# A change to a kernel

A Trainium2 kernel in raw Bass. Each change is traced through the code before it is run; then its result is given, and at the end why.

## The inputs

From the reference program:

~~~python
kernel_name = 'mk_adaln_ffn_d2_seqx_r8_230b3b'
~~~

The reference program's inputs, by name, type and shape:

~~~text
x: float32 [8, 256, 128]
itok_B_0_2: int32 [8]
itok_B_0_8: int32 [8]
L0_cond_W1: float32 [128, 32]
L0_cond_b1: float32 [32]
L0_cond_v: float32 [32]
L0_ffn_gate_weight: float32 [8, 128]
L0_ffn_w1: float32 [8, 512, 128]
L0_ffn_b1: float32 [8, 512]
L0_ffn_w2: float32 [8, 128, 512]
L0_ffn_b2: float32 [8, 128]
L1_cond_W1: float32 [10, 128, 32]
L1_cond_b1: float32 [10, 32]
L1_cond_W2: float32 [10, 32, 128]
L1_cond_b2: float32 [10, 128]
L1_cond_gamma: float32 [10, 128]
L1_cond_beta: float32 [10, 128]
L1_ffn_gate_w: float32 [128, 8]
L1_ffn_w1: float32 [8, 128, 512]
L1_ffn_b1: float32 [8, 512]
L1_ffn_w2: float32 [8, 512, 128]
L1_ffn_b2: float32 [8, 128]
L1_ffn_gamma: float32 [128]
L1_ffn_beta: float32 [128]
~~~

## The kernel

This version passes the check below. Parts that the changes do not touch are left out, as marked.

~~~python
import numpy as np
import concourse.bass as bass
from concourse import mybir
from contextlib import ExitStack
F32 = mybir.dt.float32
F32R = mybir.dt.float32r
BF16 = mybir.dt.bfloat16
F16 = mybir.dt.float16
I32 = mybir.dt.int32
U32 = mybir.dt.uint32
ACT = mybir.ActivationFunctionType
ALU = mybir.AluOpType
AX = mybir.AxisListType
B, S, D, E, H, A = 8, 256, 128, 8, 512, 32
N = B * S
NT = N // 128
# ... lines 17 to 19 left out
BIG = 1.0e30
# ... lines 21 to 32 left out
AT = {
# ... lines 34 to 66 left out
    "add": 1.5,
# ... lines 68 to 104 left out
    out += [(0, e, 3, e) for e in range(4, 8)]
    out += [(0, e, 3, e) for e in range(4)]
    out += [(1, e, 3, None) for e in range(E)]
    return out
KEPT = 1.8
W16 = 3.7
WARM = [52, 14, 10, 62]
SHARE, SHARE0, SHARE1 = 0.75, 1.0, 1.0
def build_adaln_ffn(nc, t, out):
    STEPS = step_order()
    NS0 = 32
    US = 4 * NS0
    UD = US + 2 * NTL
    UNITS = [("dense", s, c) for s in range(NS0) for c in range(4)]
    UNITS += [("tile", i, h) for i in range(NTL) for h in range(2)]
    UNITS += [("dense", s, c) for s in range(NS0, NS0 + E) for c in range(4)]
    SPL0 = [c for c in range(4) if c not in FULL[0]]
    NF = len(FULL[0])
    NU = len(UNITS)
    def unit0(s):
        return 4 * s if s < NS0 else UD + 4 * (s - NS0)
    RES = [("dense", s) for s in range(NS0)] + [("tile", i) for i in range(NTL)] + [("dense", s) for s in range(NS0, NS0 + E)]
    res_of = {x: q for q, x in enumerate(RES)}
    def last_unit(q):
        kind, v = RES[q]
        return unit0(v) + 3 if kind == "dense" else US + 2 * v + 1
    with ExitStack() as ctx:
        def sb(name, shape, dt=F32):
            return ctx.enter_context(nc.sbuf_tensor(name, shape, dt))
        def sem(name):
            return ctx.enter_context(nc.semaphore(name))
        scr = [nc.dram_tensor(f"gates{i}", [NT, E, 128], F32, kind="Internal").ap() for i in range(2)]
        acc = sb("acc", [128, N])
        first = sb("first", [128, E * 1024])
        w16 = first[:, :].bitcast(F16)
        ysv = first[:, 0:ND * 512].rearrange("p (s n) -> p s n", n=512)
        attn = first[:, 0:512]
        xtm = first[:, N:N + NT * (D + 1)].rearrange("p (t d) -> p t d", t=NT)
        f1 = N + NT * (D + 1)
        ETa = first[:, f1:f1 + 8 * S].rearrange("p (k s) -> p k s", k=4)
        ident = sb("ident", [128, 128])
        identb = sb("identb", [128, 128], BF16)
# ... lines 147 to 153 stand in the diff
        b1c, vc, vm = cst[:, 0:1], cst[:, 1:2], cst[:, 2:2 + 2 * B]
        vz = sb("vz", [128, 2 * B])
# ... lines 156 to 162 stand in the diff
        suf = first[0:B, f0 + 2 * S + 2:f0 + 3 * S + 4]
        cl = first[0:B, f0 + 3 * S + 4:f0 + 4 * S + 4]
        mrow = first[0:B, f0 + 4 * S + 4:f0 + 5 * S + 4]
        scol = sb("scol", [128, NT])
        rr = sb("rr", [128, 2, 2, 2])
        Gs = sb("Gs", [128, NGS, 512])
        ptm = Gs[:, 0, :].rearrange("p (k n) -> p k n", k=2)
        pT = Gs[:, 1, :].rearrange("p (k n) -> p k n", k=2)
        def ET(b):
            return ETa[:, b, :] if b < 4 else Gs[:, b - 2, :]
        gw0 = sb("gw0", [D, E])
        gw1 = sb("gw1", [D, E])
        L32 = sb("L32", [128, NT * E])
        L2 = sb("L2", [128, NT * E])
        junk = sb("junk", [128, 3, NT * E], BF16)
        G0 = sb("G0", [128, NT * E])
        cnt3 = sb("cnt3", [128, 2, 4], BF16)
        bis = sb("bis", [128, 8])
        bisj = sb("bisj", [128, 4])
        inc_i = sb("inc_i", [128, 1], I32)
        cur_i = sb("cur_i", [128, 2], I32)
        cand = sb("cand", [128, 4], I32)
        bitc = sb("bitc", [128, 16 * 3], I32)
        gT0 = sb("gT0", [128, 128])
        b1f = [sb(f"b1f{i}", [128, 4 * E]) for i in range(2)]
        b2f = sb("b2f", [E, D])
        b2T = [sb(f"b2T{i}", [D, E]) for i in range(2)]
        xh = sb("xh", [128, 2, N // 2], F16)
        xl = sb("xl", [128, 2, N // 2], F16)
        hr = sb("hr", [128, B * 128 + 2 * S], F32R)
        selr = hr[:, 0:B * 128]
        mh = hr[:, B * 128:B * 128 + S]
        ml = hr[:, B * 128 + S:B * 128 + 2 * S]
        xbh = sb("xbh", [128, 512], F16)
        xbl = sb("xbl", [128, 512], F16)
        ident16 = sb("ident16", [128, 128], F16)
        h16 = sb("h16", [128, NH, 512], F16)
        l16 = sb("l16", [128, NH, 512], F16)
        scx = nc.dram_tensor("sorted_in", [E * CAP + TS, 2 * D], F16, kind="Internal").ap()
        scy = nc.dram_tensor("sorted_out", [NTL * TS, D], F32, kind="Internal").ap()
        xs = sb("xs", [128, TA, 2 * D], F16)
# ... lines 204 to 264 left out
        bank = [ctx.enter_context(nc.psum_tensor(f"bank{i}", [128, 512], F32)) for i in range(8)]
        ld = {}
        def load_sem(name):
            ld[name] = sem("ld_" + name)
            return ld[name]
# ... lines 270 to 280 left out
        s_ws = sem("s_ws")
        s_wh = sem("s_wh")
        s_wv = sem("s_wv")
        s_w16h = sem("s_w16h")
        s_w16 = sem("s_w16")
        s_w2b = [sem(f"s_w2b{e}") for e in range(E)]
        s_w2f = sem("s_w2f")
        t_rk = sem("t_rk")
        t_ix = sem("t_ix")
        t_pl = sem("t_pl")
        t_te = sem("t_te")
        t_z = sem("t_z")
        t_zm = sem("t_zm")
        t_sc = sem("t_sc")
        t_xr = [sem(f"t_xr{i}") for i in range(NX)]
        t_tr = sem("t_tr")
        t_xl = sem("t_xl")
        t_fg = sem("t_fg")
        t_yo = sem("t_yo")
        t_ys = [sem(f"t_ys{i}") for i in range(2)]
        t_yg = [sem(f"t_yg{i}") for i in range(TA)]
        t_mo1 = sem("t_mo1")
        t_mo = sem("t_mo")
        t_moe = sem("t_moe")
        s_raw = [sem(f"s_raw{i}") for i in range(2)]
        s_G = [sem(f"s_G{i}") for i in range(NGS)]
        s_scr = sem("s_scr0")
        s_scr1 = [sem(f"s_scr1_{g}") for g in range(NG)]
        s_gtb = [sem(f"s_gtb{i}") for i in range(GA)]
        s_out = sem("s_out")
        p_at = sem("p_at")
        p_th = sem("p_th")
        p_sc = sem("p_sc")
        p_v = sem("p_v")
        p_m = sem("p_m")
        p_col = sem("p_col")
        p_pm = sem("p_pm")
        p_ex = sem("p_ex")
        p_po = sem("p_po")
        p_no = sem("p_no")
        p_tr = sem("p_tr")
        p_ev = sem("p_ev")
# ... lines 323 to 328 stand in the diff
        b_sum = sem("b_sum")
        b_upd = sem("b_upd")
        b_g = sem("b_g")
        b_gt = sem("b_gt")
        b_ev = sem("b_ev")
        m_h = sem("m_h")
        m_hs = sem("m_hs")
        m_xa = sem("m_xa")
        m_mv = sem("m_mv")
        m_rs = sem("m_rs")
        m_n1 = sem("m_n1")
        m_u = sem("m_u")
        m_xh = sem("m_xh")
        m_xs = sem("m_xs")
        m_oh = sem("m_oh")
        m_x2 = sem("m_x2")
        m_mv2 = sem("m_mv2")
        m_rs2 = sem("m_rs2")
        m_n2 = sem("m_n2")
        m_x2T = sem("m_x2T")
        m_nT = sem("m_nT")
        m_xn = sem("m_xn")
        m_sp = sem("m_sp")
        m_lg = sem("m_lg")
        m_d = sem("m_d")
        m_e = sem("m_e")
        m_dd = sem("m_dd")
        m_cw = sem("m_cw")
        m_cT = sem("m_cT")
        m_cE = sem("m_cE")
        m_one = sem("m_one")
        chain = {"dve": [sem("c_dve"), 0], "pool": [sem("c_pool"), 0], "act": [sem("c_act"), 0]}
        def link(eng, who, ins):
            c = chain[who]
            c[1] += 1
            ins.then_inc(c[0], 1)
            eng.wait_ge(c[0], c[1])
        Q = {k: [] for k in ("pe", "act", "dve", "pool", "sp")}
        def at(q, pos, fn):
            Q[q].append((pos, len(Q[q]), fn))
        def spread(q, who, pos, step, parts):
            reached = {}
# ... lines 371 to 464 left out
        def misc_bank(eng, key):
# ... lines 466 to 468 left out
            return bank[i]
        regs = {}
        def tile_number(eng, name, i):
# ... lines 472 to 474 left out
            if (name, i) not in regs:
# ... lines 476 to 479 left out
                for m, r in enumerate(held):
                    regs[(name, i + m)] = eng.snap(r, donate=True, min_val=0, max_val=top)
            return regs[(name, i)]
        def expert_weights(r, off):
            return w16[:, off:off + (E - 1) * 2048 + 128][:, bass.ds(r, 128)]
        def pe_m1(u):
            kind, v, c = UNITS[u]
            o = bank[u % 4]
# ... lines 488 to 535 left out
        def pe_m2(u):
            kind, v, c = UNITS[u]
            q = res_of[(kind, v)]
            o = bank[4 + q % 2]
# ... lines 540 to 584 left out
        def act_gelu(u):
            kind, v, c = UNITS[u]
            def fn(act):
# ... lines 588 to 594 left out
                if kind == "tile":
                    for k in range(2):
                        last = act.activation(h32[:, u % NH, k * TS:k * TS + TS], bank[u % 4][:, k * TS:k * TS + TS],
                                              ACT.Gelu, bias=b1f[1][:, 2 * c + k:2 * c + k + 4 * (E - 1) + 1][:, bass.ds(r, 1)],
# ... lines 599 to 602 left out
                act.activation(h32[:, u % NH, :], bank[u % 4][:, :],
                               ACT.Gelu if layer else ACT.Gelu_apprx_tanh,
                               bias=b1f[layer][:, e * 4 + c:e * 4 + c + 1],
                               scale=1.0 / (WS * XS) if layer else 1.0 / (WS * XP)).then_inc(s_g, 1)
            return fn
        def hi_part(q, u):
            def fn(eng):
# ... lines 610 to 612 left out
                if q == "act":
                    eng.activation(dst, h32[:, u % NH, :], ACT.Copy, scale=HS).then_inc(s_hia, 1)
# ... lines 615 to 617 left out
        def lo_part(u):
            def fn(dve):
# ... lines 620 to 624 left out
                dve.scalar_tensor_tensor(l16[:, slot(u), :], h32[:, u % NH, :], HS, h16[:, slot(u), :],
                                         ALU.mult, ALU.subtract).then_inc(s_lo, 1)
# ... lines 627 to 638 left out
        def keep(s):
            def fn(act):
                act.wait_ge(s_m2, 4 * s + 4)
                act.activation(ysv[:, s, :], bank[4 + s % 2][:, :], ACT.Copy).then_inc(s_ysv, 1)
# ... lines 643 to 645 left out
        def gated(i, v):
            def fn(dve):
# ... lines 648 to 655 left out
                else:
                    q = res_of[("dense", v)]
                    dve.wait_ge(s_m2, last_unit(q) + 1)
                    src = bank[4 + q % 2][:, :]
                layer, e, _, _ = STEPS[v]
                dve.scalar_tensor_tensor(o, src, b2T[layer][:, e:e + 1], Gs[:, j % NGS, :], ALU.add, ALU.mult)\
                    .then_inc(s_tmp, 1)
            return fn
        def copied(i, kind, v):
            def fn(act):
                if i >= NTMP:
                    act.wait_ge(s_acc, i - NTMP + 1)
                if kind == "moe":
                    act.wait_ge(t_moe, 4 * v + 4)
                    src = bank[mb[("moe", v)][0]]
                else:
                    act.wait_ge(m_x2T, v + 1)
                    src = bank[mb[("x2T", v)][0]]
                act.activation(tmp[:, i % NTMP, :], src[:, :], ACT.Copy).then_inc(s_tma, 1)
            return fn
        def add(i, kind, v):
            g = group_of(kind, v)
            def fn(eng):
# ... lines 679 to 684 left out
                eng.tensor_tensor(a, a, tmp[:, i % NTMP, :], ALU.add).then_inc(s_acc, 1)
            return fn
        for i, (pos, kind, v) in enumerate(terms):
# ... lines 688 to 691 left out
            if i + 1 in done0.values():
                at("dve", pos + 0.05, add(i, kind, v))
            else:
                at("pool", pos + AT["add"], add(i, kind, v))
        def load_gates(j):
# ... lines 697 to 699 left out
            def fn(sp):
# ... lines 701 to 707 left out
                sp.dma_start(Gs[:, j % NGS, :].rearrange("q (t p) -> q t p", t=4),
                             src.to_broadcast([128, 4, 128])).then_inc(s_G[j % NGS], 16)
# ... lines 710 to 741 left out
        def scale_w(k):
            def fn(eng):
                eng.wait_ge(s_raw[k % 2], loaded(k))
                raw = wraw[:, k % 2, :]
                if k == 0:
                    eng.activation(raw, raw, ACT.Copy, scale=WS).then_inc(s_ws, 1)
# ... lines 748 to 753 left out
        def high_w(k):
            raw = wraw[:, k % 2, :]
            w2r, w2h, _ = w2_parts(k)
            def by_act(act):
                act.wait_ge(s_ws, k + 1)
                act.activation(wh[:, k, :], raw[:, 0:512], ACT.Copy)
                act.activation(w2h, w2r, ACT.Copy).then_inc(s_wh, 1)
# ... lines 761 to 765 left out
        def low_w(k):
            raw = wraw[:, k % 2, :]
            w2r, w2h, w2l = w2_parts(k)
            def fn(pool):
                pool.wait_ge(s_wh, k + 1)
                pool.tensor_tensor(wl[:, k, :], raw[:, 0:512], wh[:, k, :], ALU.subtract).then_inc(s_w, 1)
                if NF:
                    pool.tensor_scalar(w2[:, k, 0:NF * 128], raw[:, 512:512 + NF * 128], HS, None, ALU.mult)
                pool.tensor_tensor(w2l, w2r, w2h, ALU.subtract).then_inc(s_wv, 1)
            return fn
        last_kept = max(where[("y", s)] for s in range(ND))
        def w16_high(k):
            e = ORDER16[k - NL]
            def fn(act):
                act.wait_ge(s_raw[k % 2], loaded(k))
                act.wait_ge(*in_tmp(last_kept))
                act.activation(w16[:, e * 2048:e * 2048 + 1024], wraw[:, k % 2, :], ACT.Copy, scale=WS).then_inc(s_w16h, 1)
            return fn
        def w16_low(k):
            e = ORDER16[k - NL]
            def fn(dve):
                dve.wait_ge(s_w16h, k - NL + 1)
                dve.scalar_tensor_tensor(w16[:, e * 2048 + 1024:e * 2048 + 2048], wraw[:, k % 2, :], WS,
                                         w16[:, e * 2048:e * 2048 + 1024], ALU.mult, ALU.subtract).then_inc(s_w16, 1)
            return fn
        for k in range(NL + E):
            if k < NL:
                at("act" if k == 0 else "pool", EX[0] - 0.5 if k == 0 else w_free(k) + 0.1, scale_w(k))
                at("act" if k == 0 else "pool", EX[0] - 0.4 if k == 0 else w_free(k) + 0.2, high_w(k))
                at("pool", w_free(k) + 0.3, low_w(k))
            else:
                at("act", w_pos(k) + AT["w16h"], w16_high(k))
                at("dve", w_pos(k) + AT["w16l"], w16_low(k))
            if k:
                at("sp", -60.0 + k if k < 2 else w_pos(k - 2) + AT["raw"], load_w(k))
        def load_w2b(e):
            def fn(sp):
                if e == 0:
                    sp.wait_ge(s_m2, US)
                raw = t["w_1"][:, e, 512:1024].rearrange("p (c n) -> p c n", c=4)[:, FULL[1][0]:4:2, :]
                sp.dma_start(w2[:, e, 0:256].rearrange("p (c n) -> p c n", c=2), raw).then_inc(s_w2b[e], 16)
            return fn
        def scale_w2b(e):
            def fn(pool):
                pool.wait_ge(s_w2b[e], 16)
                pool.tensor_scalar(w2[:, e, 0:256], w2[:, e, 0:256], WS * HS, None, ALU.mult).then_inc(s_w2f, 1)
            return fn
        for e in range(E):
            at("sp", US + 8.2 + 2.0 * e, load_w2b(e))
            at("pool", US + 14.2 + 2.0 * e, scale_w2b(e))
        for name in ("c0", "c1", "ids", "xtm", "bitc", "ident", "ty", "sel", "identb", "g0"):
# ... lines 817 to 845 stand in the diff
            act.dma_start(ids[:, :], t["ids"].rearrange("(a n) -> a n", a=1)).then_inc(ld["ids"], 16)
            act.dma_start(cst[:, :], t["cst"]).then_inc(ld["c1"], 16)
            load_x(act, 2)
            load_x(act, 3)
            act.dma_start(ty[:, :], t["ids"][0:B].rearrange("(n a) -> n a", a=1)).then_inc(ld["ty"], 16)
            act.dma_start(ident[:, :], t["ident"]).then_inc(ld["ident"], 16)
            act.dma_start(identb[:, :], t["identb"]).then_inc(ld["identb"], 16)
            act.dma_start(gw0[:, :], t["gw0"]).then_inc(ld["g0"], 16)
            act.dma_start(b1f[0][:, :], t["b1_0"]).then_inc(ld["g0"], 16)
        at("sp", -100, sp_loads)
        at("sp", -57.5, sp_loads2)
        at("act", -101, act_loads)
        for name in ("b2T0", "b2T1", "b2f1", "b1f1", "gw1", "fgr", "iota8", "sort", "lang"):
            load_sem(name)
        def sp_consts(sp):
            for i in range(2):
                sp.dma_start(b2T[i][:, :], t[f"b2T_{i}"]).then_inc(ld[f"b2T{i}"], 16)
            sp.dma_start(b2f[:, :], t["b2_1"]).then_inc(ld["b2f1"], 16)
            sp.dma_start(b1f[1][:, :], t["b1_1"]).then_inc(ld["b1f1"], 16)
            sp.dma_start(gw1[:, :], t["gw1"]).then_inc(ld["gw1"], 16)
            sp.dma_start(fgr[:, :], t["fgr"].to_broadcast([128, 2 * D])).then_inc(ld["fgr"], 16)
            sp.dma_start(iota8[:, :, :], t["iota8"]).then_inc(ld["iota8"], 16)
            sp.dma_start(triu[:, :], t["triu"]).then_inc(ld["sort"], 16)
            sp.dma_start(it256[:, :], t["it256"]).then_inc(ld["sort"], 16)
            sp.dma_start(region[:, :], t["region"]).then_inc(ld["sort"], 16)
        zr = scx.rearrange("(n p c) d -> n p (c d)", p=128, c=ZC)
        def sp_zero(i):
            def fn(sp):
                if i == 0:
                    sp.wait_ge(t_zm, 3)
                sp.dma_start(zr[i, :, :], zer[:, :].bitcast(F16)).then_inc(t_z, 16)
            return fn
        def sp_lang(b):
            def fn(sp):
                if b == 0:
                    sp.wait_ge(m_one, 3)
                r = sp.value_load(lid[0:1, b:b + 1], min_val=0, max_val=LANGS - 1)
                sp.dma_start(cw1[:, b, :], t["cw1"][bass.ds(r, 1), :, :].rearrange("a p c -> p (a c)")).then_inc(ld["lang"], 16)
                sp.dma_start(cb1[:, b:b + 1], t["cb1"][bass.ds(r, 1), :].rearrange("a p -> p a")).then_inc(ld["lang"], 16)
                sp.dma_start(cw2[0:A + 1, b, :], t["cw2"][bass.ds(r, 1), :, :].rearrange("a p c -> p (a c)"))\
                    .then_inc(ld["lang"], 16)
            return fn
        def sp_scales(sp):
            sp.wait_ge(p_no, B)
            for b in range(B):
                r = sp.value_load(lid[0:1, b:b + 1], min_val=0, max_val=LANGS - 1)
                sp.dma_start(gbc[:, b, :], t["gbc"][bass.ds(r, 1), :].to_broadcast([128, 2 * D])).then_inc(ld["lang"], 16)
        def behind(k):
            return w_pos(k - 2) + AT["raw"] + 0.1
        at("sp", behind(2), sp_consts)
        for i in range(NZ):
            at("sp", behind(3 + i // 5) + 0.1 * (i % 5), sp_zero(i))
        for b in range(B):
# ... lines 899 to 904 stand in the diff
        def pe_prologue(pe):
            pe.wait_ge(p_one, 1)
            warm(pe, WARM[0])
            pe.wait_ge(ld["c0"], 16)
            for g in range(NG):
                pe.wait_ge(ld[f"x{g}"], 16)
                last = pe.matmul(bank[0][g * A:g * A + A, :], w1c[:, :], acc[:, g * 512:g * 512 + 512], start=True, stop=True)
            last.then_inc(p_at, 1)
            warm(pe, WARM[1])
            pe.wait_ge(p_v, 1)
            pe.wait_ge(p_th, 1)
            for p in range(2):
                last = pe.matmul(bank[4][0:B, 0:S], vz[:, p * B:p * B + B], attn[:, p * S:p * S + S],
                                 start=(p == 0), stop=(p == 1))
            last.then_inc(p_sc, 1)
            warm(pe, WARM[2])
            pe.wait_ge(ld["ident"], 16)
            pe.wait_ge(p_row, 1)
            for l in range(2):
                last = pe.transpose(bank[5][:, l * B:l * B + B], rows[:, l * 128:l * 128 + 128], ident[0:B, 0:B])
            last.then_inc(p_sc, 1)
        def exponent(b):
            def fn(pe):
                if b == 0:
                    warm(pe, WARM[3])
# ... lines 930 to 936 stand in the diff
                    pe.wait_ge(p_ex, 2 * (b - 1))
                o = bank[EB[b]][:, :]
# ... lines 939 to 945 stand in the diff
                o = misc_bank(pe, ("po", b))
                if b == 0:
                    pe.wait_ge(ld["xtm"], 16)
                    pe.wait_ge(p_one, 2)
                pe.wait_ge(p_ex, 2 * b + 2)
                for j in range(2):
                    for l in range(2):
                        last = pe.matmul(o[:, j * 256:j * 256 + D + 1], ET(b)[:, l * S + j * 128:l * S + j * 128 + 128],
                                         xtm[:, 2 * b + l, :], start=(l == 0), stop=(l == 1))
                last.then_inc(p_po, 1)
            return fn
        def trans(b):
            def fn(pe):
                o = misc_bank(pe, ("pt", b))
                pe.wait_ge(p_no, b + 1)
                for j in range(2):
                    last = pe.transpose(o[:, j * 128:j * 128 + 128], ptm[:, b % 2, j * 128:j * 128 + 128], ident[:, :])
                last.then_inc(p_tr, 1)
            return fn
        def logit(b):
            def fn(pe):
                o = misc_bank(pe, ("pl", b))
                if b == 0:
                    pe.wait_ge(ld["g0"], 32)
                pe.wait_ge(p_ev, b + 1)
                for j in range(2):
                    last = pe.matmul(o[:, j * E:j * E + E], pT[:, b % 2, j * 128:j * 128 + 128], gw0[:, :],
                                     start=True, stop=True)
                last.then_inc(p_lg, 1)
            return fn
        def evac(b):
            def fn(act):
                act.wait_ge(p_tr, b + 1)
                if b >= 2:
                    act.wait_ge(p_lg, b - 1)
                    act.wait_ge(p_x, b - 1)
                act.activation(pT[:, b % 2, :], bank[mb[("pt", b)][0]][:, 0:256], ACT.Copy).then_inc(p_ev, 1)
            return fn
        def norm(b):
            def fn(dve):
                def ln(ins):
                    link(dve, "dve", ins)
                pb = bank[mb[("po", b)][0]]
# ... lines 989 to 995 stand in the diff
                                             rr[:, b % 2, 1, j:j + 1], None, ALU.mult)
                last.then_inc(p_no, 1)
            return fn
        def xsplit(b):
            def fn(dve):
                dve.wait_ge(p_ev, b + 1)
                o_h = xh[:, b // 4, (b % 4) * S:(b % 4) * S + S]
                o_l = xl[:, b // 4, (b % 4) * S:(b % 4) * S + S]
                link(dve, "dve", dve.tensor_scalar(o_h, pT[:, b % 2, :], XP, None, ALU.mult))
                dve.scalar_tensor_tensor(o_l, pT[:, b % 2, :], XP, o_h, ALU.mult, ALU.subtract).then_inc(p_x, 1)
            return fn
        def logcopy(b):
            def fn(dve):
                dve.wait_ge(p_lg, b + 1)
                dve.tensor_copy(L32[:, 2 * b * E:2 * b * E + 2 * E], bank[mb[("pl", b)][0]][:, 0:2 * E]).then_inc(p_lc, 1)
            return fn
        at("pe", -100, pe_prologue)
        for b in range(B):
            p = PB[b]
            at("pe", mpos[("po", b)], pooled(b))
            at("dve", p + PD[0], norm(b))
            at("pe", mpos[("pt", b)], trans(b))
            at("act", p + PD[2] if b > 1 else EX[4 + b] + 0.5, evac(b))
            at("dve", p + PD[3] if b > 1 else PT[b] + 0.1, xsplit(b))
            at("pe", mpos[("pl", b)], logit(b))
            at("dve", p + PD[5] if b > 1 else mpos[("pl", b)] + 0.1, logcopy(b))
        def act_prologue(act):
            act.wait_ge(p_one, 1)
            act.activation(junk[0:1, 0, 0:1], onesb[0:1, 0:1], ACT.Tanh)
# ... lines 1025 to 1030 stand in the diff
                act.wait_ge(p_pm, i + 1)
                for l in range(2):
                    act.activation(ET(i)[:, l * S:l * S + S], bank[EB[i]][:, l * S:l * S + S], ACT.Exp,
                                   bias=scol[:, l * B + i:l * B + i + 1], scale=-1.0).then_inc(p_ex, 1)
                if i == B - 1:
                    act.wait_ge(ld["g0"], 32)
            return fn
        for b in range(B):
            at("pe", EX[b], exponent(b))
            at("act", EX[b] + 0.45, act_exponent(b))
        at("act", -100, act_prologue)
        def dve_prologue(dve):
            def ln(ins):
                link(dve, "dve", ins)
            dve.memset(onesb[:, :], 1.0).then_inc(p_one, 1)
            dve.memset(xtm[:, :, D:D + 1], 1.0).then_inc(p_one, 1)
            dve.wait_ge(ld["c1"], 16)
            dve.tensor_scalar(vz[:, :], vm[:, :], vc[:, 0:1], None, ALU.mult).then_inc(p_v, 1)
# ... lines 1049 to 1072 stand in the diff
        def bis_count(r):
            def fn(dve):
                def ln(ins):
                    link(dve, "dve", ins)
                if r == 0:
                    dve.wait_ge(ld["bitc"], 16)
                    dve.wait_ge(p_lc, B)
                    dve.tensor_scalar(junk[:, 0, :], L32[:, :], 0.0, None, ALU.is_ge, ALU.add, accum_out=cnt3[:, 0, 0:1])\
                        .then_inc(b_cnt, 1)
                    return
                dve.wait_ge(b_upd, r)
                for i in range(3 if r > 1 else 1):
                    last = dve.tensor_scalar(junk[:, i, :], L2[:, :], cand[:, i:i + 1].bitcast(F32), None, ALU.is_ge,
                                             ALU.add, accum_out=cnt3[:, r % 2, i:i + 1])
                last.then_inc(b_cnt, 1)
            return fn
        def bis_sum(r):
            def fn(pe):
                o = misc_bank(pe, ("bis", r))
                if r == 0:
                    pe.wait_ge(p_one, 1)
                pe.wait_ge(b_cnt, r + 1)
                n = 3 if r > 1 else 1
                pe.matmul(o[:, 0:n], onesb[:, :], cnt3[:, r % 2, 0:n], start=True, stop=True).then_inc(b_sum, 1)
            return fn
        def bis_update(r):
            def fn(dve):
                def ln(ins):
                    link(dve, "dve", ins)
                o = bank[mb[("bis", r)][0]]
                dve.wait_ge(b_sum, r + 1)
                if r == 0:
                    ln(dve.tensor_scalar(bis[:, 0:1], o[:, 0:1], float(T_POS), None, ALU.is_lt))
                    ln(dve.tensor_scalar(bis[:, 1:2], bis[:, 0:1], -2.0, 1.0, ALU.mult, ALU.add))
                    ln(dve.tensor_scalar(bis[:, 2:3], bis[:, 0:1], float(KTH - T_POS), float(T_POS), ALU.mult, ALU.add))
                    ln(dve.tensor_scalar(L2[:, :], L32[:, :], bis[:, 1:2], None, ALU.mult))
                    ln(dve.memset(cur_i[:, :], 0))
                    dve.tensor_copy(cand[:, 0:3], bitc[:, 0:3]).then_inc(b_upd, 1)
                    return
                n = 3 if r > 1 else 1
                shift = 30 if r == 1 else 30 - 2 * (r - 1)
                ln(dve.tensor_scalar(bisj[:, 0:n], o[:, 0:n], bis[:, 2:3], None, ALU.is_ge, ALU.add,
                                     accum_out=bis[:, 3:4]))
                ln(dve.tensor_scalar(inc_i[:, :], bis[:, 3:4], float(2 ** shift), None, ALU.mult))
                ln(dve.tensor_tensor(cur_i[:, r % 2:r % 2 + 1], cur_i[:, (r + 1) % 2:(r + 1) % 2 + 1], inc_i[:, :],
                                     ALU.bitwise_or))
                if r < 16:
                    dve.tensor_tensor(cand[:, 0:3], bitc[:, 3 * r:3 * r + 3],
                                      cur_i[:, r % 2:r % 2 + 1].to_broadcast([128, 3]), ALU.bitwise_or)\
                        .then_inc(b_upd, 1)
                else:
                    ln(dve.tensor_scalar(bis[:, 4:5], cur_i[:, 0:1].bitcast(F32), bis[:, 1:2], None, ALU.mult))
# ... lines 1125 to 1135 left out
        def gates0_ev(act):
            act.wait_ge(b_gt, 1)
            act.activation(gT0[:, :], bank[mb[("gT0", 0)][0]][:, 0:128], ACT.Copy,
# ... lines 1139 to 1145 left out
        def mid(g):
            m = M0[g]
            def pe_h(pe):
# ... lines 1149 to 1152 left out
                for i in range(2):
                    b = 2 * g + i
                    last = pe.matmul(o[0:A, i * S:i * S + S], cw1[:, b, :], acc[:, b * S:b * S + S], start=True, stop=True)
                last.then_inc(m_h, 1)
            def act_h(act):
                o = bank[mb[("h", g)][0]]
# ... lines 1159 to 1164 left out
                for i in range(2):
                    b = 2 * g + i
                    act.activation(hTs[0:A, i * S:i * S + S], o[0:A, i * S:i * S + S], ACT.Relu,
                                   bias=cb1[:, b:b + 1]).then_inc(m_hs, 1)
# ... lines 1169 to 1194 left out
            def rstd(k, ready, done):
                def fn(pool):
                    pool.wait_ge(ready, g + 1)
                    link(pool, "pool", pool.tensor_scalar(rs[:, k, :], mv[:, k, :, 1], EPS, None, ALU.add))
                    pool.tensor_tensor(rs[:, k, :], rs[:, k, :], mhalf[:, :], ALU.pow).then_inc(done, 1)
                return fn
            def dve_s1(dve):
                o = bank[mb[("xa", g)][0]]
# ... lines 1203 to 1207 left out
                for i in range(4):
                    last = dve.scalar_tensor_tensor(n1[:, i * 128:i * 128 + 128], o[:, i * 128:i * 128 + 128], mv[:, 0, i, 0:1],
                                                    gbc[:, 2 * g + i // 2, 0:D], ALU.subtract, ALU.mult)
                last.then_inc(m_n1, 1)
            def dve_s2(dve):
# ... lines 1213 to 1217 left out
                for i in range(4):
                    last = dve.scalar_tensor_tensor(x2[:, i * 128:i * 128 + 128], n1[:, i * 128:i * 128 + 128], rs[:, 0, i:i + 1],
                                                    gbc[:, 2 * g + i // 2, D:2 * D], ALU.mult, ALU.add)
# ... lines 1221 to 1226 left out
            def dve_n2a(dve):
# ... lines 1228 to 1230 left out
                for i in range(4):
                    last = dve.scalar_tensor_tensor(n1[:, i * 128:i * 128 + 128], x2[:, i * 128:i * 128 + 128], mv[:, 1, i, 0:1],
                                                    fgr[:, 0:D], ALU.subtract, ALU.mult)
                last.then_inc(m_u, 1)
            def dve_n2(dve):
# ... lines 1236 to 1240 left out
                for i in range(4):
                    last = dve.scalar_tensor_tensor(n2f[:, i * 128:i * 128 + 128], n1[:, i * 128:i * 128 + 128], rs[:, 1, i:i + 1],
                                                    fgr[:, D:2 * D], ALU.mult, ALU.add)
# ... lines 1244 to 1246 left out
            def act_rows(act):
                act.wait_ge(m_n2, g + 1)
                act.activation(rows_of(0), n2f[:, :].rearrange("p (t d) -> p t d", t=4), ACT.Copy).then_inc(m_xh, 1)
            def pool_rows(pool):
                pool.wait_ge(m_xh, g + 1)
                pool.tensor_tensor(rows_of(1), n2f[:, :].rearrange("p (t d) -> p t d", t=4), rows_of(0), ALU.subtract)\
# ... lines 1253 to 1265 left out
            def act_xn(act):
                o = bank[mb[("nT", g)][0]]
# ... lines 1268 to 1270 left out
                act.activation(xn32[:, :], o[:, :], ACT.Copy, scale=1.0 / XS).then_inc(m_xn, 1)
            def dve_split(dve):
                dve.wait_ge(m_xn, g + 1)
                link(dve, "dve", dve.tensor_scalar(xbh[:, :], xn32[:, :], XS, None, ALU.mult))
                dve.scalar_tensor_tensor(xbl[:, :], xn32[:, :], XS, xbh[:, :], ALU.mult, ALU.subtract).then_inc(m_sp, 1)
# ... lines 1276 to 1283 left out
            def dve_lg(dve):
                o = bank[mb[("lg", g)][0]][:, 0:32].rearrange("p (t e) -> p t e", t=4)
# ... lines 1286 to 1293 left out
            def choice():
# ... lines 1295 to 1308 left out
                def _(dve):
                    dve.tensor_tensor(dd[:, :], mx8[:, :, 1], mx8[:, :, 0], ALU.subtract).then_inc(m_dd, 1)
# ... lines 1311 to 1317 left out
                def _(dve):
                    for k in range(2):
                        last = dve.tensor_tensor(oh[:, k, :, :], iota8[:, :, :], ixf[:, :, k:k + 1].to_broadcast([128, 4, E]),
                                                 ALU.is_equal)
# ... lines 1322 to 1324 left out
                if g < GA:
                    @part
                    def _(dve):
# ... lines 1328 to 1331 left out
                        return dve.tensor_tensor(OB[:, sl, :], oh[:, 0, :, :], oh[:, 1, :, :], ALU.add)
                    for i in range(4 * g, 4 * g + 4):
                        @part
                        def _(dve, i=i):
                            ins = dve.tensor_tensor(cumb[:, i + 1, :], cumb[:, i, :], OB[:, i, :], ALU.add)
# ... lines 1337 to 1340 left out
            def weights():
# ... lines 1342 to 1345 left out
                def _(dve):
                    dve.wait_ge(m_oh, g + 1)
                    dve.wait_ge(m_e, g + 1)
                    return dve.tensor_scalar(c4[:, :, 0], ee[:, :], 1.0, None, ALU.add)
# ... lines 1350 to 1356 left out
                def _(dve):
# ... lines 1358 to 1361 left out
                    for k in range(2):
                        last = dve.tensor_tensor(oh[:, k, :, :], oh[:, k, :, :], wk[:, :, k:k + 1].to_broadcast([128, 4, E]),
# ... lines 1364 to 1366 left out
                def _(dve):
                    dve.tensor_tensor(cw[:, :, :], oh[:, 0, :, :], oh[:, 1, :, :], ALU.add).then_inc(m_cw, 1)
# ... lines 1369 to 1373 left out
            def act_cE(act):
# ... lines 1375 to 1377 left out
                act.activation(cwT[:, :], bank[mb[("cT", g)][0]][0:32, 0:128], ACT.Copy,
# ... lines 1379 to 1389 left out
            spread("dve", "dve", m + after("stats", g), 0.15, stats(bank[mb[("xa", g)][0]], 0, m_mv, ready1))
# ... lines 1391 to 1430 left out
        def rank(g):
            sl = slice(4 * g, 4 * g + 4)
            def add_region(dve):
# ... lines 1434 to 1436 left out
                o = bank[mb[("rk", g)][0]]
                return dve.tensor_tensor(rk4[:, :, :], o[:, 0:4 * E].rearrange("p (t e) -> p t e", e=E),
                                         region[:, :].unsqueeze(1).to_broadcast([128, 4, E]), ALU.add)
# ... lines 1440 to 1443 left out
            def total(dve):
                return dve.tensor_reduce(pk[:, :, sl], oh2[:, :, :, :], AX.X, ALU.add)
# ... lines 1446 to 1452 left out
        def _(dve):
            dve.wait_ge(t_zm, 3)
            dve.wait_ge(t_rk, GA)
            return dve.tensor_scalar(ci[:, :], bank[mb[("rk", GA - 1)][0]][:, 4 * E:5 * E], float(TS - 1), None, ALU.add)
# ... lines 1457 to 1463 left out
        def _(dve):
            dve.tensor_scalar(e8[:, 2, :], e8[:, 0, :], -1.0, float(CAP), ALU.mult, ALU.add)
            return dve.tensor_tensor_scan(e8[:, 1, :], e8[:, 0, :], zer[:, 0:E], 0.0, ALU.add, ALU.add)
        @tiles
        def _(dve):
            return dve.tensor_tensor(cmp_[:, :, :], e8[:, 1:2, :].to_broadcast([128, NTL, E]),
                                     it256[:, :].unsqueeze(2).to_broadcast([128, NTL, E]), ALU.is_le)
        @tiles
        def _(dve):
            dve.tensor_reduce(tef[:, 0, :], cmp_[:, :, :], AX.X, ALU.add)
            return dve.tensor_tensor(cmp2[:, :, :], cmp_[:, :, :], e8[:, 2:3, :].to_broadcast([128, NTL, E]), ALU.mult)
        @tiles
        def _(dve):
            return dve.tensor_reduce(tef[:, 1, :], cmp2[:, :, :], AX.X, ALU.add)
        @tiles
        def _(dve):
            dve.tensor_scalar(tei[:, 0, :], tef[:, 0, :], float(E - 1), 2048.0, ALU.min, ALU.mult)
            dve.tensor_scalar(tei[:, 1, :], tef[:, 0, :], float(E - 1), 4.0, ALU.min, ALU.mult)
            return dve.tensor_tensor(tef[:, 1, :], tef[:, 1, :], it256[:, :], ALU.add)
        @tiles
        def _(dve):
            dve.tensor_scalar(tei[:, 2, :], tef[:, 1, :], float(E * CAP), None, ALU.min).then_inc(t_te, 1)
# ... lines 1486 to 1489 left out
        def _(dve):
            dve.wait_ge(t_te, 1)
            return dve.tensor_tensor(e8[:, 3, :], e8[:, 1, :], e8[:, 0, :], ALU.subtract)
        @places
        def _(dve):
            return dve.tensor_tensor(e8[:, 3, :], e8[:, 3, :], region[:, :], ALU.subtract)
        @places
        def _(dve):
            for k in range(2):
                last = dve.tensor_tensor(OH[:, k, :, :], OH[:, k, :, :], e8[:, 3:4, :].to_broadcast([128, TA, E]), ALU.mult)
            return last
        @places
        def _(dve):
            return dve.tensor_reduce(pk2[:, :, :], OH[:, :, :, :], AX.X, ALU.add)
        @places
        def _(dve):
            return dve.tensor_tensor(pk2[:, :, :], pk2[:, :, :], pk[:, :, :], ALU.add)
# ... lines 1507 to 1509 left out
        def scatter(g, i, k):
            def fn(pool):
# ... lines 1512 to 1516 left out
                pool.indirect_dma_start(scx, bass.IndirectOffsetOnAxis(idx[:, k, i:i + 1], 0), xs[:, i, :], None)\
# ... lines 1518 to 1536 left out
        def tile(i):
            p = tpos(i)
            def sp_in(sp):
# ... lines 1540 to 1545 left out
                r = tile_number(sp, "sp", i)
                sp.dma_start(xr[:, i % NX, :, :], scx[bass.ds(r, TS), :].rearrange("(z p) d -> p z d", p=128))\
# ... lines 1548 to 1558 left out
            def evac_x(eng):
# ... lines 1560 to 1562 left out
                o = bank[mb[("t", i)][0]][:, :].bitcast(F16)
                eng.tensor_copy(xt[:, i % NX, :], o[:, 0:2 * TS]).then_inc(t_xl, 1)
            def dve_y(dve):
# ... lines 1566 to 1568 left out
                dve.tensor_scalar(yo[:, i % 2, :], bank[4 + res_of[("tile", i)] % 2][:, 0:2 * D], 1.0 / (WS * HS), None,
# ... lines 1570 to 1581 left out
        def gather(i, k):
            n = 2 * i + k
            def fn(pool):
# ... lines 1585 to 1589 left out
                pool.indirect_dma_start(yg[:, n, :], None, scy, bass.IndirectOffsetOnAxis(idx2[:, k, i:i + 1], 0))\
                    .then_inc(t_yg[i], 16)
            return fn
        def weigh(i):
            def fn(dve):
# ... lines 1595 to 1601 left out
                dve.scalar_tensor_tensor(mo[:, i % 2, :], yg[:, n, :], wA[:, i, 1:2], mo1[:, i % 2, :],
                                         ALU.mult, ALU.add).then_inc(t_mo, 1)
            return fn
        def moe(i):
            g = i // 4
            def fn(pe):
# ... lines 1608 to 1611 left out
                else:
                    o = bank[mb[("moe", g)][0]]
# ... lines 1614 to 1625 left out
        def pool_consts(pool):
            pool.memset(selr[:, :].bitcast(F32), 0.0).then_inc(t_zm, 1)
            pool.memset(hr[:, B * 128:B * 128 + 2 * S].bitcast(F32), 0.0).then_inc(t_zm, 1)
# ... lines 1629 to 1635 left out
            pool.memset(base[:, :], float(np.float32(np.e)))
# ... lines 1637 to 1677 left out
def constants():
    def bf(v):
        return (np.ascontiguousarray(v, np.float32).view(np.uint32) >> 16).astype(np.uint16)
    l = np.arange(S)[:, None]
    j = np.arange(S)[None, :]
    allowed = np.stack([l <= j, l >= j, l != j])
    mask = np.where(allowed, 0.0, BIG).astype(np.float32)
    cnt = allowed.sum(axis=1).astype(np.float32)
    maskt = np.zeros((3, 128, 514), np.float32)
    for c in range(2):
        maskt[:, :, c * S:c * S + S] = mask[:, c * 128:c * 128 + 128, :]
        maskt[:, :, 2 * S + c] = cnt[:, c * 128:c * 128 + 128]
# ... lines 1690 to 1700 left out
    return {
        "maskt": bf(maskt),
# ... lines 1703 to 1705 left out
        "identb": bf(np.eye(128)),
# ... lines 1707 to 1712 left out
def kernel(**inputs):
# ... lines 1714 to 1719 left out
    a = {
        "xT": c(x.T),
        "xtm": c(x.reshape(NT, 128, D).transpose(1, 0, 2)),
        "ids": c(np.concatenate([i["itok_B_0_2"], i["itok_B_0_8"]])),
# ... lines 1724 to 1753 left out
    for name in ("maskt", "identb", "triu"):
# ... lines 1755 to 1758 left out
    return c(np.asarray(r.results[0]["out_T"]).T).reshape(B, S, D)
~~~

## The check

Each version is built for the chip and then run in the instruction-level simulator with its race detector on. The run must end, and the outputs must be finite and agree with the reference within bounds. A version can fail by a data race, a semaphore race, a deadlock, NaN or inf, wrong values, a read of memory that it has not written, or a refusal by the build. The simulator fills memory that was never written with NaN and refuses most reads of bytes that still belong to an earlier tile.

## Change 1, to the kernel above

~~~diff
--- before.py
+++ after.py
@@ -147,7 +147,7 @@
         gTb = sb("gTb", [E, N])
         onesb = sb("onesb", [128, 128], BF16)
         mg = sb("mg", [128, B * 257])
-        maskt = mg[:, :].bitcast(BF16).rearrange("p (b n) -> p b n", b=B)
+        maskt = mg[:, 0:3 * 257].bitcast(BF16).rearrange("p (k n) -> p k n", k=3)
         gbc = mg[:, 0:B * 2 * D].rearrange("p (b n) -> p b n", b=B)
         w1c = sb("w1c", [D, A])
         cst = sb("cst", [128, 2 + 2 * B])
@@ -156,7 +156,7 @@
         ty = sb("ty", [B, 1], I32)
         ids = sb("ids", [1, 2 * B], I32)
         tyr, lid = ids[:, 0:B], ids[:, B:2 * B]
-        is_t = sb("is_t", [B, 4])
+        off_t = sb("off_t", [B, 4])
         f0 = N + NT * (D + 1) + 8 * S
         rows = first[0:B, f0:f0 + S]
         pre = first[0:B, f0 + S:f0 + 2 * S + 2]
@@ -323,6 +323,7 @@
         p_lg = sem("p_lg")
         p_x = sem("p_x")
         p_row = sem("p_row")
+        p_off = sem("p_off")
         p_lc = sem("p_lc")
         p_one = sem("p_one")
         b_cnt = sem("b_cnt")
@@ -817,29 +818,19 @@
             load_sem(name)
         for g in range(NG):
             load_sem(f"x{g}")
-        for b in range(B):
-            load_sem(f"mask{b}")
+        load_sem("mask")
         def load_x(eng, g):
             eng.dma_start(acc[:, g * 512:g * 512 + 512], t["xT"][:, g * 512:g * 512 + 512]).then_inc(ld[f"x{g}"], 16)
-        def load_mask(eng, b):
-            r = eng.value_load(tyr[0:1, b:b + 1], min_val=0, max_val=2)
-            eng.dma_start(maskt[:, b, :], t["maskt"][bass.ds(r, 1), :, :].rearrange("a p c -> p (a c)"))\
-                .then_inc(ld[f"mask{b}"], 16)
         def sp_loads(sp):
             sp.dma_start(w1c[:, :], t["w1c"]).then_inc(ld["c0"], 16)
             load_x(sp, 0)
             load_x(sp, 1)
-            sp.wait_ge(ld["ids"], 16)
-            for b in range(0, B, 2):
-                load_mask(sp, b)
+            sp.dma_start(maskt[:, :, :], t["maskt"].rearrange("k p c -> p k c")).then_inc(ld["mask"], 16)
             load_w(0)(sp)
             sp.dma_start(xtm[:, :, 0:D], t["xtm"]).then_inc(ld["xtm"], 16)
         def pool_loads(pool):
             pool.wait_ge(t_zm, 1)
             pool.dma_start(selr[0:B, :], t["sel"]).then_inc(ld["sel"], 16)
-            pool.wait_ge(ld["ids"], 16)
-            for b in range(1, B, 2):
-                load_mask(pool, b)
         def sp_loads2(sp):
             sp.dma_start(bitc[:, :], t["bitc"]).then_inc(ld["bitc"], 16)
         def act_loads(act):
@@ -899,6 +890,12 @@
             at("sp", behind(6 + b // 4) + 0.1 * (b % 4), sp_lang(b))
         at("sp", 14, sp_scales)
         EB = [0, 1, 2, 3, 4, 5, 4, 5]
+        kinds = {}
+        def mask_kind(eng, name, b):
+            if name not in kinds:
+                eng.wait_ge(ld["ids"], 16)
+                kinds[name] = [eng.value_load(tyr[0:1, i:i + 1], min_val=0, max_val=2) for i in range(B)]
+            return bass.ds(kinds[name][b], 1)
         def warm(pe, n):
             for _ in range(n):
                 pe.matmul(bank[7][:, 0:128], onesb[:, :], onesb[:, :], start=True, stop=True)
@@ -930,7 +927,7 @@
                     pe.wait_ge(p_m, 1)
                     pe.wait_ge(ld["sel"], 16)
                     pe.wait_ge(ld["identb"], 16)
-                pe.wait_ge(ld[f"mask{b}"], 16)
+                    pe.wait_ge(ld["mask"], 16)
                 if b == 5:
                     pe.wait_ge(p_col, 1)
                 if b >= 6:
@@ -939,7 +936,8 @@
                 sl = selr[:, b * 128:b * 128 + 128]
                 pe.matmul(o, sl, mh.unsqueeze(1).to_broadcast([128, 2, S]), start=True, stop=False)
                 pe.matmul(o, sl, ml.unsqueeze(1).to_broadcast([128, 2, S]), start=False, stop=False)
-                pe.matmul(o, identb[:, :], maskt[:, b, 0:512], start=False, stop=True).then_inc(p_pm, 1)
+                pe.matmul(o, identb[:, :], maskt[:, mask_kind(pe, "pe", b), 0:512].rearrange("p a n -> p (a n)"),
+                          start=False, stop=True).then_inc(p_pm, 1)
             return fn
         def pooled(b):
             def fn(pe):
@@ -989,7 +987,8 @@
                 dve.wait_ge(p_po, b + 1)
                 if b >= 2:
                     dve.wait_ge(p_tr, b - 1)
-                ln(dve.tensor_tensor(rr[:, b % 2, 0, :], pb[:, D:512:256], maskt[:, b, 512:514], ALU.mult))
+                ln(dve.tensor_tensor(rr[:, b % 2, 0, :], pb[:, D:512:256],
+                                     maskt[:, mask_kind(dve, "dve", b), 512:514].rearrange("p a n -> p (a n)"), ALU.mult))
                 ln(dve.reciprocal(rr[:, b % 2, 1, :], rr[:, b % 2, 0, :]))
                 for j in range(2):
                     last = dve.tensor_scalar(ptm[:, b % 2, j * 128:j * 128 + 128], pb[:, j * 256:j * 256 + D],
@@ -1025,6 +1024,10 @@
             act.wait_ge(ld["c1"], 16)
             act.wait_ge(p_at, 1)
             act.activation(attn, bank[0][:, :], ACT.Tanh, bias=b1c[:, :]).then_inc(p_th, 1)
+            act.wait_ge(p_off, 1)
+            act.wait_ge(p_sc, 1)
+            act.activation(rows, bank[4][0:B, 0:S], ACT.Copy).then_inc(p_row, 1)
+            act.activation(cl[:, :], bank[4][0:B, 0:S], ACT.Identity, bias=off_t[:, 2:3]).then_inc(p_row, 1)
             act.wait_ge(p_col, 1)
         def act_exponent(i):
             def fn(act):
@@ -1049,24 +1052,21 @@
             dve.memset(pre[:, 0:1], -BIG)
             dve.memset(suf[:, S + 1:S + 2], -BIG)
             dve.wait_ge(ld["ty"], 16)
-            dve.tensor_scalar(is_t[:, 0:1], ty[:, :], 0.0, None, ALU.is_equal)
-            ln(dve.tensor_scalar(is_t[:, 1:2], ty[:, :], 1.0, None, ALU.is_equal))
-            ln(dve.tensor_tensor(is_t[:, 3:4], is_t[:, 0:1], is_t[:, 1:2], ALU.add))
-            ln(dve.tensor_scalar(is_t[:, 2:3], is_t[:, 3:4], -1.0, 1.0, ALU.mult, ALU.add))
+            for k in range(3):
+                last = dve.tensor_scalar(off_t[:, k:k + 1], ty[:, :], float(k), -BIG, ALU.is_equal, ALU.mult)
+            last.then_inc(p_off, 1)
             dve.wait_ge(t_zm, 2)
             dve.wait_ge(p_sc, 1)
-            dve.tensor_copy(rows, bank[4][0:B, 0:S]).then_inc(p_row, 1)
-            dve.wait_ge(p_row, 1)
-            ln(dve.tensor_tensor_scan(pre[:, 1:S + 1], rows[:, :], rows[:, :], -BIG, ALU.max, ALU.max))
-            ln(dve.tensor_tensor_scan(suf[:, S:0:-1], rows[:, ::-1], rows[:, ::-1], -BIG, ALU.max, ALU.max))
+            sc, low = bank[4][0:B, 0:S], pre[:, 0:1].to_broadcast([B, S])
+            ln(dve.tensor_tensor_scan(pre[:, 1:S + 1], sc, low, -BIG, ALU.max, ALU.max))
+            ln(dve.tensor_tensor_scan(suf[:, S:0:-1], sc[:, ::-1], low, -BIG, ALU.max, ALU.max))
+            dve.wait_ge(p_row, 2)
+            ln(dve.scalar_tensor_tensor(cl[:, :], pre[:, 0:S], off_t[:, 1:2], cl[:, :], ALU.add, ALU.max))
+            ln(dve.scalar_tensor_tensor(mrow, suf[:, 2:S + 2], off_t[:, 0:1], cl[:, :], ALU.add, ALU.max))
+            ln(dve.tensor_copy(mh[0:B, :], mrow))
+            dve.tensor_tensor(ml[0:B, :], mrow, mh[0:B, :].bitcast(F32), ALU.subtract).then_inc(p_m, 1)
             dve.wait_ge(p_sc, 2)
             dve.tensor_copy(scol[:, :], bank[5][:, 0:NT]).then_inc(p_col, 1)
-            ln(dve.tensor_tensor(cl[:, :], pre[:, 0:S], suf[:, 2:S + 2], ALU.max))
-            ln(dve.tensor_scalar(cl[:, :], cl[:, :], is_t[:, 2:3], None, ALU.mult))
-            ln(dve.scalar_tensor_tensor(cl[:, :], pre[:, 1:S + 1], is_t[:, 0:1], cl[:, :], ALU.mult, ALU.add))
-            ln(dve.scalar_tensor_tensor(mrow, suf[:, 1:S + 1], is_t[:, 1:2], cl[:, :], ALU.mult, ALU.add))
-            ln(dve.tensor_copy(mh[0:B, :], mrow))
-            dve.tensor_tensor(ml[0:B, :], mrow, mh[0:B, :].bitcast(F32), ALU.subtract).then_inc(p_m, 1)
         at("dve", -100, dve_prologue)
         NALL = N * E
         T_POS = NALL - KTH + 1
~~~

### Trace

1. Inventory, in diff order.
- `maskt` becomes three mask kinds in `mg[:, 0:3*257]`. `gbc` still covers the same buffer.
- `is_t` [B,4] becomes `off_t` [B,4].
- Semaphore `p_off` is new.
- Eight mask semaphores become one, `ld["mask"]`. SP issues one DMA. The SP and Pool waits on `ld["ids"]` and their register loads go.
- `mask_kind` adds register loads on PE and DVE.
- `exponent` waits `ld["mask"]` once, at b == 0, and indexes `maskt` by register. `norm` also indexes `maskt` by register, on DVE.
- `act_prologue` now copies `bank[4]` to `rows` and, with a bias, to `cl`, incrementing `p_row` twice.
- `dve_prologue` computes offsets, scans straight from `bank[4]` with `low = pre[:, 0:1]`, and combines by max. `scol` moves to the end.

2. Mask layout. 3*257 = 771 fp32 columns, which is 1542 bf16 = 3*514. The host array is [3, 128, 514], and `"k p c -> p k c"` gives [128, 3, 514]. Partitions stay in dim 0. Columns 0:512 hold the mask and 512:514 hold the counts. The shapes agree.

3. Are the masks landed before use? PE waits `ld["mask"]` at 16 in exponent(0) and stays in order for b = 1..7. DVE reads `maskt` in `norm(b)` after `p_po >= b + 1`, which PE raises after that wait. The `gbc` overwrite waits `p_no >= B`, which follows the last read at b = 7. PE's own mask reads precede `p_ex` and `p_po`, hence `p_no`. Both directions are closed.

4. Register loads. `mask_kind` waits `ld["ids"]` at 16 on each engine before loading eight values. Bounds are 0..2, matching three slabs. b = 0 loads and b = 3 or 7 reuse. `.rearrange("p a n -> p (a n)")` with a = 1 gives [128,512] and [128,2]. How many registers PE and DVE have left cannot be seen.

5. Removed waits on `ids`. SP later does `sp.value_load(lid[...])` in `sp_lang(0)` after `m_one >= 3`. Is the ids DMA still ordered before it? `sp_scales` is safe, because `p_no >= 8` comes from DVE after its ids wait. For `sp_lang` the deciding positions (`w_pos`) and the writers of `m_one` are left out. If `behind(6)` lies past 14, the scales' wait covers it. This stays open and is not used as a finding. Pool's remaining printed work reads no ids.

6. Values of the row maximum. Kind 0 allows l <= j, kind 1 l >= j, kind 2 l != j. `off_t[:, k]` is -1e30 for ty == k, else zero.
- `cl = score + off2` keeps l = j for kinds 0 and 1.
- `max(pre[:, 0:S] + off1, cl)` adds l < j for kinds 0 and 2.
- `max(suf[:, 2:S+2] + off0, .)` adds l > j for kinds 1 and 2.
- At j = 0, `pre[0]` = -1e30. With kind 1 the sum is -2e30, which is finite.
- At j = 255, `suf[257]` = -1e30 is the written sentinel.

The maths is right in all three kinds. The scan is max(max(state, score), -1e30), a plain running maximum.

7. Handshakes. ACT waits `p_off` 1 and `p_sc` 1, then raises `p_row` to 1 and 2. PE needs `p_row` 1 for the transposes, then raises `p_sc` to 2. DVE needs `p_row` 2, then later `p_sc` 2. PE's score matmul needs `p_v` and `p_th`, both issued before any of this. No cycle is present. Increments on `p_row` come only from ACT, in order.

8. Reuse of banks 4 and 5. Exponent(4) writes `bank[4]` after PE's `p_m` wait, and `p_m` follows both DVE scans and `p_row >= 2`. Exponent(5) waits `p_col`. These writes are ordered behind the reads.

9. Who reads `bank[4]` meanwhile? ACT: `act.activation(rows, bank[4][0:B, 0:S], ...)` and `act.activation(cl[:, :], bank[4][0:B, 0:S], ...)`. DVE: both scans read `sc = bank[4][0:B, 0:S]`. Both engines are released by the same `p_sc >= 1`. DVE's other wait right before the scans is `t_zm` 2, and ACT's right before its reads is `p_off` 1, raised before the scans. The wait that joins them, `dve.wait_ge(p_row, 2)`, stands after both scans. So two engines stream the same bank, partitions 0..7, one quadrant, with nothing ordering them. Under the Trainium skill's "PSUM — Partial Sum Buffer", two engines in one bank and quadrant collide even when both only read, and readers get wrong data. The removed code had only the DVE `tensor_copy` reading the bank and scanned from SBUF `rows`, so this pair is new.

10. `low = pre[:, 0:1].to_broadcast([B, S])` is read by the scans. Its writer is `dve.memset(pre[:, 0:1], -BIG)`, which has no increment. Formerly three `ln(...)` links followed the memset. Now the three offset ops carry only `last.then_inc(p_off, 1)`, and DVE never waits `p_off`. Does `p_sc >= 1` imply the memset finished? PE raises it after `p_v`, which DVE issues before the memset, and `p_th`, which rests on ACT. `t_zm` is Pool's. So no completion wait stands between the memset and the first scan's read. "VectorE: DVE Perf Modes" in the Trainium skill reports that one intervening DVE op removed the staleness it measured, and three stand here. Yet it also says the drain does not make a same-engine read-after-write safe. The kernel links such pairs elsewhere, as in `link(dve, "dve", ...)`. This is a second unordered pair, in SBUF.

11. Remaining DVE pairs. The second scan follows an `ln`. `cl` is written by ACT before `p_row` 2, then updated in place under `ln`. `mrow`, `mh` and `ml` are linked, and `t_zm >= 2` precedes the `mh`/`ml` writes. ACT's read of `off_t[:, 2:3]` follows `p_off`, which is on the third op, the one writing column 2. These close.

12. Operand legality. Each scan has one PSUM input and one SBUF input. ACT reads PSUM with an SBUF [8,1] bias. Partitions start at 0 throughout. Nothing breaks a stated rule.

13. Weighing. Values, landing of masks and handshakes hold. Two unordered pairs remain in the prologue: ACT against DVE on `bank[4]`, released by one semaphore value so that they overlap, and the memset against the scan's `low` operand. Both are met early, before any output. The forecast is a data race, a bank conflict included. The doubt is whether the detector counts read against read or the same-engine pair.

Verdict before the run: it fails with a data race (chance of passing: 24 in 100).

### Result

The version failed with a data race.

~~~text
RaceCondition: Single-core race (core 0)
READ(first) without proper synchronization with prior op WRITE(first) which is DVE instruction #4, but this READ is only synchronized with DVE instructions through #3.
Prior Instruction I-6972 : DVE Memset out=[dt.float32@first_set+6416:[[8192, 8], [1, 1]]] mode=Const constant=4048155338 
Current Instruction I-6980 : DVE TensorScalarPtr wait:S[p_sc]>=1 out=[dt.float32@first_set+6417:[[8192, 8], [1, 256]]] in=[dt.float32@bank4_set:[[512, 8], [1, 256]], -1000000000000000000000000000000, dt.float32@first_set+6416:[[8192, 8], [0, 256]]] op0=AluOpType.max reverse0=False op1=AluOpType.max reverse1=False apply_transpose=False is_tensor_scalar_addr=False is_scalar_tensor_tensor=True is_tensor_tensor_scan=True negate_second_output=False  update:S[c_dve]++1
~~~

## Trying a fix

Step 10 found it: DVE instruction #4 is the memset of `pre[:, 0:1]`, and the first scan, I-6980, reads it as `low`. Its `p_sc` wait proves only instructions through #3, `vz`. Step 9's unordered `bank[4]` readers need an order too. A completion wait must precede the scan.

~~~diff
--- before.py
+++ after.py
@@ -870,4 +870,5 @@
             def fn(sp):
                 if b == 0:
+                    sp.wait_ge(ld["ids"], 16)
                     sp.wait_ge(m_one, 3)
                 r = sp.value_load(lid[0:1, b:b + 1], min_val=0, max_val=LANGS - 1)
@@ -1051,5 +1052,5 @@
             dve.tensor_scalar(vz[:, :], vm[:, :], vc[:, 0:1], None, ALU.mult).then_inc(p_v, 1)
             dve.memset(pre[:, 0:1], -BIG)
-            dve.memset(suf[:, S + 1:S + 2], -BIG)
+            ln(dve.memset(suf[:, S + 1:S + 2], -BIG))
             dve.wait_ge(ld["ty"], 16)
             for k in range(3):
@@ -1058,8 +1059,8 @@
             dve.wait_ge(t_zm, 2)
             dve.wait_ge(p_sc, 1)
+            dve.wait_ge(p_row, 2)
             sc, low = bank[4][0:B, 0:S], pre[:, 0:1].to_broadcast([B, S])
             ln(dve.tensor_tensor_scan(pre[:, 1:S + 1], sc, low, -BIG, ALU.max, ALU.max))
             ln(dve.tensor_tensor_scan(suf[:, S:0:-1], sc[:, ::-1], low, -BIG, ALU.max, ALU.max))
-            dve.wait_ge(p_row, 2)
             ln(dve.scalar_tensor_tensor(cl[:, :], pre[:, 0:S], off_t[:, 1:2], cl[:, :], ALU.add, ALU.max))
             ln(dve.scalar_tensor_tensor(mrow, suf[:, 2:S + 2], off_t[:, 0:1], cl[:, :], ALU.add, ALU.max))
~~~

The link after the `suf` memset waits for instruction #5 and thereby #4, covering both sentinels. The earlier `p_row` wait puts both ACT reads of `bank[4]` before the scans; ACT needs only `p_off` and `p_sc`, so no cycle arises. SP regains the `ids` wait that step 5 left open. Counts and space stay safe, since `link` counts for itself. The doubt is a register shortage or another race that the first one hid. Chance of passing: 82 in 100.

The patched version passed the check.

The run confirms that the reported pair is ordered; it was not run on a chip. The patch cures the fault and gives up the overlap of ACT's copies with DVE's scans. Either of two edits would order the pair: the new link does, and so does the moved `p_row` wait, because ACT raises `p_row` only after `p_off`, which is on a DVE op behind the memset. The run does not separate the two. No run tested the `bank[4]` order alone, and whether `sp_lang` needs the `ids` wait rests on left-out lines. "ACT needs only `p_off` and `p_sc`" is false: `act_prologue` earlier waits `p_one`, `ld["c1"]` and `p_at`, which adds no cycle.

## Why change 1 failed

The message itself gives the deciding rule: a read needs synchronization with the prior write, even on one engine. Before the change the scans did not read the sentinel, and the three `ln(...)` calls on `is_t` made DVE wait for ops behind the memset.

For this pair the chip is not settled: VectorE: DVE Perf Modes says the drain does not make such a read safe, yet one intervening op removed the measured staleness.

The trace in hindsight. The forecast was right. Step 10 reached the reported pair and the broken chain through `p_v`; step 13 listed it beside the bank conflict of step 9 and did not separate which the checker meets first. Step 10 is false in "three stand here": the `suf` memset and three offset ops make four between the memset and the scan.

The result settles step 13's doubt about the same-engine pair: the detector does count it. It does not settle step 9, since no run shows whether the check counts two reads of `bank[4]`. The patched version orders them by the earlier `p_row` wait. Without an order, reads that overlap on a chip raise a collision error and can return wrong data; no version was run on one. The registers that step 4 could not count sufficed in the patched version. The patched version does not answer step 5's question, because that version adds the `ids` wait.

To carry over. When a change removes linked ops or makes a memset cell an operand of an earlier instruction, find the semaphore wait that covers that memset, on the same engine too. When a second engine begins reading a PSUM bank, check that the two readers are ordered, or that they use different banks or different 32-partition quadrants of the bank.
